# A change to a kernel

A Trainium2 kernel in raw Bass. Each change is traced through the code before it is run; then its result is given, and at the end why.

## The inputs

From the reference program:

~~~python
kernel_name = 'mk_flamingo_gated_d4_seqx_r8_059d29'
~~~

The reference program's inputs, by name, type and shape:

~~~text
x: float32 [16, 128, 128]
ctx_1024: float32 [16, 128, 128]
mask_BxS2_bk0: bool [16, 128]
mask_BxSxS2_ik1: int32 [16, 128, 128]
g_xattn: float32 [4]
g_ffn: float32 [4]
L0_xattn_wq: float32 [128, 128]
L0_xattn_wk: float32 [128, 128]
L0_xattn_wv: float32 [128, 128]
L0_xattn_wo: float32 [128, 128]
L0_ffn_router_w: float32 [8, 128]
L0_ffn_router_b: float32 [8]
L0_ffn_expert_w: float32 [8, 128, 128]
L0_ffn_expert_b: float32 [8, 128]
L1_xattn_Wq: float32 [1024, 128]
L1_xattn_Wk: float32 [1024, 128]
L1_xattn_Wv: float32 [1024, 128]
L1_xattn_Wu: float32 [128, 1024]
L1_xattn_bu: float32 [128]
L1_xattn_qn_w: float32 [64]
L1_xattn_qn_b: float32 [64]
L1_xattn_kn_w: float32 [64]
L1_xattn_kn_b: float32 [64]
L1_ffn_Wr: float32 [128, 8]
L1_ffn_br: float32 [8]
L1_ffn_W_up: float32 [4, 128, 341]
L1_ffn_b_up: float32 [4, 341]
L1_ffn_W_down: float32 [8, 341, 128]
L1_ffn_b_down: float32 [8, 128]
L2_xattn_Wq: float32 [128, 1024]
L2_xattn_Wkv: float32 [128, 2048]
L2_xattn_Wout: float32 [1024, 128]
L2_xattn_b_out: float32 [128]
L2_ffn_gate_w1: float32 [128, 128]
L2_ffn_gate_b1: float32 [128]
L2_ffn_gate_w2: float32 [8, 128]
L2_ffn_gate_b2: float32 [8]
L2_ffn_W1: float32 [512, 128]
L2_ffn_b1: float32 [512]
L2_ffn_W2: float32 [128, 512]
L2_ffn_b2: float32 [128]
L2_ffn_TW1: float32 [8, 512, 128]
L2_ffn_Tb1: float32 [8, 512]
L2_ffn_TW2: float32 [8, 128, 512]
L2_ffn_Tb2: float32 [8, 128]
L3_xattn_gamma: float32 [128]
L3_xattn_beta: float32 [128]
L3_ffn_Wq: float32 [128, 128]
L3_ffn_Wk: float32 [128, 128]
L3_ffn_Wv: float32 [128, 128]
L3_ffn_Wo: float32 [128, 128]
L3_ffn_bo: float32 [128]
L3_ffn_Wr: float32 [128, 8]
L3_ffn_We1: float32 [8, 128, 512]
L3_ffn_be1: float32 [8, 512]
L3_ffn_We2: float32 [8, 512, 128]
L3_ffn_be2: float32 [8, 128]
L3_ffn_ln1_g: float32 [128]
L3_ffn_ln1_b: float32 [128]
L3_ffn_ln2_g: float32 [128]
L3_ffn_ln2_b: float32 [128]
~~~

## The kernel

This version passes the check below. Parts that the changes do not touch are left out, as marked.

~~~python
from contextlib import ExitStack
import numpy as np
import concourse.bass as bass
from concourse import mybir
F32 = mybir.dt.float32
I32 = mybir.dt.int32
U32 = mybir.dt.uint32
U8 = mybir.dt.uint8
BF16 = mybir.dt.bfloat16
ALU = mybir.AluOpType
ACT = mybir.ActivationFunctionType
AX = mybir.AxisListType
B, S, D = 16, 128, 128
H = 16
# ... lines 15 to 17 left out
TOP = 4
LOG_EXP = "natural_log_exp_and_others"
def await_count(engine, semaphore, count):
    engine.wait_ge(semaphore, count)
    if not isinstance(count, int):
        engine.nop(nofuse=True)
class Item:
    def __init__(self, turn, offset, unroll, total):
        self.turn, self.offset, self.unroll = turn, offset, unroll
        self.number = turn * unroll + offset
        self.alive = not isinstance(turn, int) or 0 <= self.number < total
# ... lines 29 to 37 left out
    def slot(self, buffers):
        return self.offset % buffers
    def part(self, parts):
        return self.turn * (self.unroll // parts) + self.offset // parts, self.offset % parts
    def older_than(self, k):
        return not isinstance(self.turn, int) or self.number >= k
# ... lines 44 to 55 left out
def col(tensor, index, width=128):
    if isinstance(index, int):
        return tensor[:, index * width:(index + 1) * width]
    return tensor[:, bass.ds(index * width, width)]
class Norm:
    def __init__(self, nc, ctx, name, shared, eps=EPS):
        self.nc, self.k, self.eps = nc, shared, eps
        sem = lambda what: nc.alloc_semaphore(f"{name}_norm_{what}")
# ... lines 64 to 66 left out
        self.stats = ctx.enter_context(nc.sbuf_tensor(f"{name}_stats", [128, 2, 8], F32))
# ... lines 68 to 93 left out
    def transpose(self, pe, item, out):
        await_count(pe, self.normed, item.number + 1)
        pe.transpose(out, self.xn[:, item.slot(2), :], self.k.ident[:, :]).then_inc(self.turned, 1)
# ... lines 97 to 99 left out
def stage_input_norm(nc, k):
    with ExitStack() as ctx:
        sem = lambda what: nc.alloc_semaphore(f"in_{what}")
        stats = ctx.enter_context(nc.sbuf_tensor("in_stats", [128, B, 6], F32))
        moments = ctx.enter_context(nc.sbuf_tensor("in_moments", [128, B, 2], F32))
# ... lines 105 to 134 left out
def stage_correlation(nc, k):
    with ExitStack() as ctx:
        sem = lambda what: nc.alloc_semaphore(f"cor_{what}")
        sb = lambda what, shape, dt=F32: ctx.enter_context(nc.sbuf_tensor(f"cor_{what}", shape, dt))
# ... lines 139 to 144 left out
        copied, spectra, spectra_kept = sem("copied"), sem("spectra"), sem("spectra_kept")
# ... lines 146 to 250 left out
        rows = sb("rows", [128, B * 8])
        chain, exp_ready, shifted = sem("chain"), sem("exp_ready"), sem("shifted")
        with nc.Block(no_gpsimd_drain=True) as block:
            @block.vector
            def _(dve):
# ... lines 256 to 261 left out
                w3 = w[:, :].rearrange("p (b i) -> p b i", i=TOP)
# ... lines 263 to 282 left out
        moments, stats = sb("moments", [128, B, 2]), sb("stats", [128, B, 6])
# ... lines 284 to 286 left out
        v_bank, mix_bank, g_bank, y_bank = k.ps[0:2], k.ps[2:4], k.ps[4:6], k.ps[6:8]
# ... lines 288 to 374 left out
        last = dve.bn_aggr(moments[:, b, :], stats[:, b, :])
# ... lines 376 to 402 left out
def router_softmax(nc, k, name):
    with ExitStack() as ctx:
        top = ctx.enter_context(nc.sbuf_tensor(f"{name}_top", [128, B], F32))
        chain, shifted, exped = (nc.alloc_semaphore(f"{name}_{what}")
# ... lines 407 to 448 left out
def stage_experts_0(nc, k):
# ... lines 450 to 455 left out
        chain = nc.alloc_semaphore("e0_pick")
# ... lines 457 to 475 left out
    with ExitStack() as ctx:
        moments = ctx.enter_context(nc.sbuf_tensor("e0_moments", [128, B, 2], F32))
        add_experts_0(nc, k, moments)
        norm_pass(nc, k, "e0", moments)
def add_experts_0(nc, k, moments):
    with ExitStack() as ctx:
        sem = lambda what: nc.alloc_semaphore(f"e0_{what}")
        xs = ctx.enter_context(nc.sbuf_tensor("e0_xs", [128, 2, 2, D], F32))
        stats = ctx.enter_context(nc.sbuf_tensor("e0_stats", [128, B, 6], F32))
        staged, experts_done, summed = sem("staged"), sem("experts_done"), sem("summed")
        updated, sums_taken = sem("updated"), sem("sums_taken")
        scaled = ctx.enter_context(nc.sbuf_tensor("e0_scaled", [128, 2 * H * 64], F32))
# ... lines 488 to 547 left out
def stage_head_attention(nc, k, name, wq, wk, wv, wo, bias_row, gate, qk_norm=None, key_mask=None):
    W = 64
# ... lines 550 to 557 left out
    with ExitStack() as ctx:
        sem = lambda what: nc.alloc_semaphore(f"{name}_{what}")
        sb = lambda what, shape, dt=F32: ctx.enter_context(nc.sbuf_tensor(f"{name}_{what}", shape, dt))
        xs, cs, cv = sb("xs", [128, 2, D]), sb("cs", [128, 2, D]), sb("cv", [128, 2, D])
        qT, kD = sb("qT", [128, 2, 8 * 128]), sb("kD", [128, 2, 8, 2, 128])
        va, oT = sb("va", [128, 2, H, W + 1]), sb("oT", [128, 2, 8 * 128])
        shifted, probs, pT = sb("shifted", [128, 2, 512]), sb("probs", [128, 2, 512]), sb("pT", [128, 2, 512])
        mx, rec, on = sb("mx", [128, 2, 4]), sb("rec", [128, 2, 4]), sb("on", [128, 2, 256])
        if qk_norm is not None:
            sq, ssq, qn = sb("sq", [128, 512]), sb("ssq", [128, 2, 8]), sb("qn", [128, 2, 512])
        staged, v_staged, cleared = sem("staged"), sem("v_staged"), sem("cleared")
# ... lines 569 to 571 left out
        scored, maxed, subtracted, exped = sem("scored"), sem("maxed"), sem("subtracted"), sem("exped")
        p_turned, p_kept = sem("p_turned"), sem("p_kept")
        v_projected, v_kept, weighted = sem("v_projected"), sem("v_kept"), sem("weighted")
        inverted, o_normed, o_turned, o_kept = sem("inverted"), sem("o_normed"), sem("o_turned"), sem("o_kept")
        y_done = sem("y_done")
        norm = Norm(nc, ctx, name, k)
        score_bank, turn_bank = [k.ps[0], k.ps[1]], [k.ps[2], k.ps[3]]
        value_bank, project_bank, qkt_bank, out_bank = k.ps[4], k.ps[5], k.ps[6], k.ps[7]
# ... lines 580 to 596 left out
        def _(pe):
# ... lines 598 to 638 left out
            def scores(i):
# ... lines 640 to 643 left out
                bank = score_bank[i.slot(2)]
# ... lines 645 to 722 left out
        def _(act):
# ... lines 724 to 740 left out
            def keep_qk(i):
                m, (b, g), p = i.number, i.part(4), (i.offset // 4) % 2
                await_count(act, qk_turned if qk_norm is not None else qk_projected, m + 1)
                bank = qkt_bank if qk_norm is not None else project_bank
# ... lines 745 to 780 left out
            def exponentials(i):
# ... lines 782 to 785 left out
                act.activation(probs[:, p, :], shifted[:, p, :], ACT.Exp, scale=W ** -0.5).then_inc(exped, 1)
# ... lines 787 to 807 left out
        def _(dve):
            def head_sums(i):
# ... lines 810 to 812 left out
                dve.tensor_reduce(ssq[:, i.slot(2), :], sq[:, :].rearrange("p (h w) -> p h w", w=W), AX.X,
                                  ALU.add).then_inc(ssq_ready, 1)
            o = value_bank[:, 0:4 * (W + 1)].rearrange("p (h w) -> p h w", h=4)
            def invert_sums(i):
                m, p = i.number, i.slot(2)
                await_count(dve, weighted, m + 1)
                dve.reciprocal(rec[:, p, :], o[:, :, W:W + 1].rearrange("p h w -> p (h w)")).then_inc(inverted, 1)
            def normalise_o(i):
                m, p = i.number, i.slot(2)
                await_count(dve, inverted, m + 1)
                if i.older_than(2):
                    await_count(dve, o_turned, m - 1)
                dve.tensor_tensor(on[:, p, :].rearrange("p (h w) -> p h w", h=4), o[:, :, 0:W],
                                  rec[:, p, :].unsqueeze(2).to_broadcast([128, 4, W]),
                                  ALU.mult).then_inc(o_normed, 1)
# ... lines 828 to 836 left out
            def maxima(i):
                await_count(dve, scored, i.number + 1)
                dve.tensor_reduce(mx[:, i.slot(2), :], score_bank[i.slot(2)][:, :].rearrange("p (h s) -> p h s", h=4),
                                  AX.X, ALU.max).then_inc(maxed, 1)
            def subtract(i):
# ... lines 842 to 845 left out
                dve.tensor_tensor(shifted[:, p, :].rearrange("p (h s) -> p h s", h=4),
                                  score_bank[p][:, :].rearrange("p (h s) -> p h s", h=4),
                                  mx[:, p, :].unsqueeze(2).to_broadcast([128, 4, S]),
                                  ALU.subtract).then_inc(subtracted, 1)
# ... lines 850 to 871 left out
def batch_of(item):
    return Item(item.turn, item.offset // 4, item.unroll // 4, B)
def centre_projections(act, k, halves, means, meaned):
    W, HEADS = 64, 2 * H
# ... lines 876 to 898 left out
def choose_tokens(nc, k, early):
# ... lines 900 to 903 left out
    with ExitStack() as ctx:
        sem = lambda what: nc.alloc_semaphore(f"choice_{what}")
        sb = lambda what, shape, dt=F32: ctx.enter_context(nc.sbuf_tensor(f"choice_{what}", shape, dt))
        floor, cand = sb("floor", [128, E], I32), sb("cand", [128, TRIED + 1, E], I32)
        above = sb("above", [128, B, TRIED, E], BF16)
        ones_bf = sb("ones", [128, 128], BF16)
# ... lines 910 to 914 left out
        chain, compared, counted, split, ranked = (sem("chain"), sem("compared"), sem("counted"), sem("split"),
                                                   sem("ranked"))
        with nc.Block(no_gpsimd_drain=True) as block:
            @block.vector
            def _(dve):
# ... lines 920 to 953 left out
                for reach in (1, 2, 4, 8):
                    dve.wait_ge(chain, done)
                    dve.tensor_tensor(sums[:, 1 - p, 1 + reach:, :], sums[:, p, 1 + reach:, :],
                                      sums[:, p, 1:B + 1 - reach, :], ALU.add).then_inc(chain, 1)
# ... lines 958 to 960 left out
                dve.tensor_tensor(rank[:, :, :], sums[:, p, 0:B, :],
                                  k.ps[3][:, 0:B * E].rearrange("p (b e) -> p b e", e=E), ALU.add).then_inc(chain, 1)
                dve.tensor_reduce(left[:, :], k.ps[1][:, 0:B * E].rearrange("p (b e) -> p e b", e=E), AX.X,
                                  ALU.add).then_inc(chain, 1)
                dve.wait_ge(chain, done + 2)
                dve.tensor_scalar(left[:, :], left[:, :], -1.0, float(CAP), ALU.mult, ALU.add).then_inc(chain, 1)
# ... lines 967 to 972 left out
                dve.tensor_tensor(rank[:, :, :], rank[:, :, :], over[:, :, :], ALU.add).then_inc(chain, 1)
# ... lines 974 to 1003 left out
def expert_quads(nc, k, name, groups, blocks, per_group, up, up_bias, down, function, finish_of, wait_for,
# ... lines 1005 to 1011 left out
    with ExitStack() as ctx:
        sem = lambda what: nc.alloc_semaphore(f"{name}_{what}")
        hidden = ctx.enter_context(nc.sbuf_tensor(f"{name}_hidden", [128, 2, NB, 512], F32))
        up_done, hidden_ready, down_done, added = (sem("up_done"), sem("hidden_ready"), sem("down_done"),
                                                   sem("added"))
        finish = finish_of(ctx)
        block = ctx.enter_context(nc.Block(no_gpsimd_drain=True))
        UPS = 3 if NB == 3 else 2
        up_bank, down_bank, turn_bank = k.ps[0:UPS], k.ps[3:7], k.ps[7]
# ... lines 1021 to 1030 left out
        def _(pe):
            for w in wait_for:
                pe.wait_ge(k.loaded[w], 16)
            def body(at):
                i = at(0)
                if i.alive and not is_ready(i):
                    m, (q, g) = i.number, i.part(groups)
                    for f, rows in enumerate(blocks):
# ... lines 1039 to 1041 left out
                        bank = up_bank_of(i, f)
# ... lines 1043 to 1045 left out
                if i.alive:
# ... lines 1047 to 1050 left out
                    for j in range(4):
                        if i.older_than(1):
                            await_count(pe, added, m * ADDS - ADDS + (j + 1) * per_group)
# ... lines 1054 to 1074 left out
        def _(dve):
            def body(at):
                i = at(1)
                if i.alive:
                    m, (q, g) = i.number, i.part(groups)
                    for j in range(4):
                        await_count(dve, down_done, m * 4 + j + 1)
                        total = col(k.XN, 4 * q + j)
                        for e in range(per_group):
                            n = m * ADDS + j * per_group + e
                            if e:
                                await_count(dve, added, n)
                            elif i.older_than(1):
                                await_count(dve, added, n - ADDS + per_group)
                            dve.scalar_tensor_tensor(
                                out=total, in0=down_bank[j][:, e * D:(e + 1) * D],
                                scalar=gate_column(k, 4 * q + j, g * per_group + e), in1=total,
                                op0=ALU.mult, op1=ALU.add).then_inc(added, 1)
                finish.vector(dve, batch_at(at), turn_bank, added, ADDS * groups)
            sweep(dve, 4 * groups, groups, finish.depth * pace + FINISH, body)
class UpdateFinish:
    depth = 0
    def __init__(self, nc, ctx, k, name, moments, gate):
        self.k, self.moments, self.gate = k, moments, gate
        sem = lambda what: nc.alloc_semaphore(f"{name}_{what}")
        self.updated, self.summed, self.spread, self.noted = sem("updated"), sem("summed"), sem("spread"), sem("noted")
        self.stats = ctx.enter_context(nc.sbuf_tensor(f"{name}_stats", [128, 8], F32))
# ... lines 1102 to 1105 left out
    def vector(self, dve, batch, bank, added, per_quad):
# ... lines 1107 to 1111 left out
        await_count(dve, added, q * per_quad + per_quad)
        dve.scalar_tensor_tensor(out=x, in0=col(self.k.XN, n), scalar=self.k.tg[:, self.gate:self.gate + 1], in1=x,
                                 op0=ALU.mult, op1=ALU.add).then_inc(self.updated, 1)
# ... lines 1115 to 1117 left out
        dve.bn_stats(self.stats[:, 0:6], x).then_inc(self.summed, 1)
        await_count(dve, self.summed, n + 1)
        dve.bn_aggr(self.stats[:, 6:8], self.stats[:, 0:6]).then_inc(self.spread, 1)
        await_count(dve, self.spread, n + 1)
        dve.tensor_copy(col(self.moments[:, :, :].rearrange("p b m -> p (b m)"), n, 2),
                        self.stats[:, 6:8]).then_inc(self.noted, 1)
def stage_experts_1(nc, k):
# ... lines 1125 to 1130 left out
    with ExitStack() as ctx:
        moments = ctx.enter_context(nc.sbuf_tensor("e1_moments", [128, B, 2], F32))
# ... lines 1133 to 1141 left out
def norm_pass(nc, k, name, moments):
    with ExitStack() as ctx:
        logged, rstd, normed, turned = (nc.alloc_semaphore(f"{name}_pass_{what}") for what in (
            "logged", "rstd", "normed", "turned"))
        block = ctx.enter_context(nc.Block(no_gpsimd_drain=True))
        bank = k.ps[0:4]
# ... lines 1148 to 1169 left out
def stage_modulated_mlp(nc, k):
    F, NM, J = 512, E + 1, 8
    R = NM * J
    CHUNKS, PER_CHUNK = 8, 4
    BANKS = CHUNKS * PER_CHUNK
    with ExitStack() as ctx:
        sem = lambda what: nc.alloc_semaphore(f"mod_{what}")
        sb = lambda what, shape, dt=F32: ctx.enter_context(nc.sbuf_tensor(f"mod_{what}", shape, dt))
# ... lines 1178 to 1187 left out
        def load_chunk(sp, n):
            rows = k.mod_weights[n * 4 * R:(n + 1) * 4 * R, :]
            sp.dma_start(slots[n % 5].rearrange("p (r f) -> p r f", r=4),
                         rows.rearrange("(r p) f -> p r f", p=R)).then_inc(loaded[n], 16)
        with nc.Block(no_gpsimd_drain=True) as block:
# ... lines 1193 to 1213 left out
            def _(act):
# ... lines 1215 to 1227 left out
                act.activation(column_bias[:, :], k.ps[5][:, 0:4 * B], ACT.Copy).then_inc(biases_kept, 1)
# ... lines 1229 to 1243 left out
        stats, moments = sb("stats", [128, 2, 8]), sb("moments", [128, B, 2])
# ... lines 1245 to 1256 left out
        with nc.Block(no_gpsimd_drain=True) as block:
# ... lines 1258 to 1315 left out
            def _(act):
                for n in range(0, BANKS, 2):
                    act.wait_ge(mixed, n + 1)
                    act.activation(rows_of(n), bank_of(n), ACT.Copy).then_inc(kept_act, 1)
                def keep_w2(n):
# ... lines 1321 to 1323 left out
                    act.activation(w2[:, n % 2, :], k.ps[6 + n % 2][:, :], ACT.Copy).then_inc(w2_ready, 1)
# ... lines 1325 to 1341 left out
            def _(dve):
# ... lines 1343 to 1352 left out
                for n in range(B):
                    if n + 2 < B:
                        keep_w1(n + 2)
                    x, p = col(k.X, n), n % 2
                    dve.wait_ge(y_done, n + 1)
                    dve.scalar_tensor_tensor(out=x, in0=k.ps[2 + p][:, 0:128], scalar=k.tg[:, 6:7], in1=x,
                                             op0=ALU.mult, op1=ALU.add).then_inc(updated, 1)
                    dve.wait_ge(updated, n + 1)
                    dve.bn_stats(stats[:, p, 0:6], x).then_inc(summed, 1)
                    dve.wait_ge(summed, n + 1)
                    dve.bn_aggr(moments[:, n, :], stats[:, p, 0:6]).then_inc(spread, 1)
        norm_pass(nc, k, "mod", moments)
def stage_masked_attention(nc, k):
    NEG = -9e15
    with ExitStack() as ctx:
        sem = lambda what: nc.alloc_semaphore(f"single_{what}")
        sb = lambda what, shape, dt=F32: ctx.enter_context(nc.sbuf_tensor(f"single_{what}", shape, dt))
# ... lines 1370 to 1372 left out
        o, stats, x_stats = sb("o", [128, 2, 512]), sb("stats", [128, 4, 6]), sb("x_stats", [128, B, 6])
        spread, moments = sb("spread", [128, 2, 4, 2]), sb("moments", [128, B, 2])
        marked, opened, scaled, based = sem("marked"), sem("opened"), sem("scaled"), sem("based")
        summed, x_summed, updated = sem("summed"), sem("x_summed"), sem("updated")
        scored, chain, shifted, exped = sem("scored"), sem("chain"), sem("shifted"), sem("exped")
        turned, kept, weighted, varied, logged, rstd = (sem(w) for w in ("turned", "kept", "weighted", "varied",
                                                                         "logged", "rstd"))
        with nc.Block(no_gpsimd_drain=True) as block:
# ... lines 1381 to 1385 left out
            def _(pool):
                pool.wait_ge(k.loaded["mask_ik1"], 16)
                for q in range(4):
                    if q:
                        pool.wait_ge(opened, 2 * q)
                    if q >= 2:
                        pool.wait_ge(shifted, q - 1)
# ... lines 1393 to 1396 left out
                    pool.tensor_scalar(open_key[:, q % 2, :], hidden_key[:, :], -1.0, 1.0, ALU.mult,
                                       ALU.add).then_inc(opened, 1)
                    if q == 1:
                        pool.wait_ge(scaled, 1)
                        for n in range(4):
                            x = k.X[:, n * 512:(n + 1) * 512].rearrange("p (b d) -> p b d", b=4)
                            pool.tensor_tensor(x, x, k.affine3(1).unsqueeze(1).to_broadcast([128, 4, D]),
                                               ALU.add).then_inc(based, 1)
            @block.tensor
            def _(pe):
                for q in range(4):
                    for j in range(4):
                        b = 4 * q + j
                        last = pe.matmul(k.ps[q][:, j * 128:(j + 1) * 128], k.XNT[:, b * 128:(b + 1) * 128],
                                         k.ctxT[:, b * 128:(b + 1) * 128], start=True, stop=True)
                    last.then_inc(scored, 1)
                for q in range(4):
# ... lines 1414 to 1416 left out
                    for j in range(4):
                        last = pe.transpose(k.ps[4 + q % 2][:, j * 128:(j + 1) * 128],
                                            probs[:, q % 2, j * 128:(j + 1) * 128], k.ident)
# ... lines 1420 to 1429 left out
            def _(act):
                act.preload_act_table_set(LOG_EXP)
                for q in range(4):
                    act.wait_ge(shifted, q + 1)
# ... lines 1434 to 1439 left out
                    act.activation(pT[:, q % 2, :], k.ps[4 + q % 2][:, :], ACT.Copy).then_inc(kept, 1)
# ... lines 1441 to 1446 left out
            def _(dve):
# ... lines 1448 to 1456 left out
                def softmax_rows(q):
                    p, l = q % 2, logits[:, q % 2, :]
                    dve.wait_ge(scored, q + 1)
# ... lines 1460 to 1464 left out
                    link(dve.tensor_tensor(l, l, fill[:, p, :], ALU.add))
                    link(dve.tensor_reduce(mx[:, p, :], four(l), AX.X, ALU.max))
                    dve.tensor_tensor(four(l), four(l), wide(mx[:, p, :]), ALU.subtract).then_inc(shifted, 1)
                def output(q):
                    p = q % 2
                    dve.wait_ge(exped, q + 1)
                    link(dve.tensor_reduce(rec[:, p, :], four(probs[:, p, :]), AX.X, ALU.add))
# ... lines 1472 to 1474 left out
                    for j in range(4):
                        dve.bn_stats(stats[:, j, :], o[:, p, j * 128:(j + 1) * 128]).then_inc(summed, 1)
                    for j in range(4):
                        dve.wait_ge(summed, 4 * q + j + 1)
                        dve.bn_aggr(spread[:, p, j, :], stats[:, j, :]).then_inc(varied, 1)
                def add(q):
                    p, x = q % 2, k.X[:, q * 512:(q + 1) * 512]
# ... lines 1482 to 1484 left out
                    for j in range(4):
                        tj = o[:, p, j * 128:(j + 1) * 128]
                        last = dve.tensor_scalar(tj, tj, spread[:, p, j, 0:1], spread[:, p, j, 1:2], ALU.subtract,
                                                 ALU.mult)
                    link(last)
                    link(dve.tensor_tensor(four(t), four(t), k.affine3(0).unsqueeze(1).to_broadcast([128, 4, D]),
                                           ALU.mult))
                    dve.wait_ge(based, q + 1)
                    dve.tensor_tensor(x, x, t, ALU.add).then_inc(updated, 1)
                    dve.wait_ge(updated, q + 1)
                    take_moments(dve, k, q, x_stats, moments, x_summed)
                dve.wait_ge(k.loaded["affine3"], 16)
                dve.tensor_scalar(k.affine3(0), k.affine3(0), k.tg[:, 3:4], None, ALU.mult)
                dve.tensor_scalar(k.affine3(1), k.affine3(1), k.tg[:, 3:4], None, ALU.mult).then_inc(scaled, 1)
                softmax_rows(0)
                softmax_rows(1)
                for q in range(4):
                    output(q)
                    if q + 2 < 4:
                        softmax_rows(q + 2)
                    if q:
                        add(q - 1)
                add(3)
        norm_pass(nc, k, "single", moments)
# ... lines 1509 to 1533 stand in the diff
            pool.memset(va[:, :, :, W:W + 1], 1.0).then_inc(cleared, 1)
            def body(at):
                i = at(PROJECT)
                if i.alive and i.offset % 4 == 0:
                    b = batch_of(i)
                    if b.older_than(2):
# ... lines 1540 to 1553 stand in the diff
            for w in ("w3", "bias3", "small3"):
                pe.wait_ge(k.loaded[w], 16)
            def body(at):
                i = at(TURN_OUT)
# ... lines 1558 to 1564 stand in the diff
                    n, p = b.number, b.slot(2)
# ... lines 1566 to 1600 stand in the diff
                i = at(TURN_P)
                if i.alive:
                    m, p = i.number, i.slot(2)
                    await_count(pe, exped, m + 1)
                    if i.older_than(2):
                        await_count(pe, p_kept, m - 1)
                    for j in range(4):
                        last = pe.transpose(turn_bank[p][:, j * 128:(j + 1) * 128],
                                            probs[:, p, j * 128:(j + 1) * 128], k.ident)
                    last.then_inc(p_turned, 1)
                i = at(OUT)
# ... lines 1612 to 1619 stand in the diff
        def _(act):
            act.preload_act_table_set(LOG_EXP)
            def body(at):
                i = at(EXP)
                if i.alive:
                    m, p = i.number, i.slot(2)
                    await_count(act, subtracted, m + 1)
                    if i.older_than(2):
                        await_count(act, p_turned, m - 1)
                    act.activation(probs[:, p, :], shifted[:, p, :], ACT.Exp, scale=W ** -0.5).then_inc(exped, 1)
                i = at(KEEP_QKV)
                if i.alive and i.offset % 4 == 0:
                    b = batch_of(i)
                    n, p = b.number, b.slot(2)
# ... lines 1634 to 1640 stand in the diff
                    act.activation(qT[:, p, :], project_bank[:, 0:128], ACT.Copy)
                    act.activation(kT[:, p, :], project_bank[:, 128:256], ACT.Copy)
                    act.activation(va[:, p, :, 0:W], project_bank[:, 256:384].rearrange("p (h w) -> p h w", w=W),
                                   ACT.Copy).then_inc(qkv_kept, 1)
                i = at(NORMALISE)
                if i.alive and i.offset % 4 == 3:
                    b, v = batch_of(i), stats[:, 7:8]
                    await_count(act, spread, b.number + 1)
                    act.activation(v, v, ACT.Ln, bias=k.eps5[:, 1:2]).then_inc(logged, 1)
                    await_count(act, logged, b.number + 1)
                    act.activation(v, v, ACT.Exp, scale=-0.5).then_inc(rstd, 1)
                i = at(TURN_O)
                if i.alive and i.offset % 4 == 3:
                    b = batch_of(i)
# ... lines 1655 to 1661 stand in the diff
                    await_count(act, p_turned, m + 1)
                    if i.older_than(2):
                        await_count(act, weighted, m - 1)
                    act.activation(pT[:, p, :], turn_bank[p][:, :], ACT.Copy).then_inc(p_kept, 1)
# ... lines 1666 to 1703 stand in the diff
                    if b.older_than(1):
                        await_count(dve, o_turned, n)
                    dve.tensor_tensor(on[:, :].rearrange("p (h w) -> p h w", h=H), o[:, :, 0:W],
                                      rec[:, :].unsqueeze(2).to_broadcast([128, H, W]), ALU.mult).then_inc(o_normed, 1)
                i = at(SCORE)
                if i.alive:
                    m, p = i.number, i.slot(2)
# ... lines 1711 to 1724 stand in the diff
                    dve.bn_aggr(stats[:, 6:8], stats[:, 0:6]).then_inc(spread, 1)
            sweep(dve, G, 8, TURN_OUT, body)
def choose_two(nc, k):
    with ExitStack() as ctx:
        sb = lambda what, shape: ctx.enter_context(nc.sbuf_tensor(f"two_{what}", shape, F32))
        best, first = sb("best", [128, 2, B]), sb("first", [128, B])
        hot, rest = sb("hot", [128, 2, B, E]), sb("rest", [128, B, E])
        weight = sb("weight", [128, 2, B])
        chain, shifted, exped = (nc.alloc_semaphore(f"two_{w}") for w in ("chain", "shifted", "exped"))
        block = ctx.enter_context(nc.Block(no_gpsimd_drain=True))
        wide = [128, B, E]
        @block.vector
        def _(dve):
            links = [0]
            def link(instruction):
                links[0] += 1
                instruction.then_inc(chain, 1)
                dve.wait_ge(chain, links[0])
            def pick(n, source):
                link(dve.tensor_reduce(best[:, n, :], source, AX.X, ALU.max))
                link(dve.tensor_tensor(hot[:, n], source, best[:, n, :].unsqueeze(2).to_broadcast(wide), ALU.is_equal))
                link(dve.tensor_tensor(hot[:, n], hot[:, n], k.down8.unsqueeze(1).to_broadcast(wide), ALU.mult))
                link(dve.tensor_reduce(first[:, :], hot[:, n], AX.X, ALU.max))
# ... lines 1748 to 1750 left out
            link(dve.scalar_tensor_tensor(out=rest[:, :, :], in0=hot[:, 0], scalar=-2.0, in1=k.logits[:, :, :],
                                          op0=ALU.mult, op1=ALU.add))
            pick(1, rest[:, :, :])
            link(dve.tensor_tensor(weight[:, 0, :], best[:, 0, :], best[:, 0, :], ALU.subtract))
            dve.tensor_tensor(weight[:, 1, :], best[:, 1, :], best[:, 0, :], ALU.subtract).then_inc(shifted, 1)
            dve.wait_ge(exped, 1)
            link(dve.tensor_tensor(first[:, :], weight[:, 0, :], weight[:, 1, :], ALU.add))
# ... lines 1758 to 1761 left out
            dve.tensor_tensor(k.gate[:, :, :], hot[:, 0], hot[:, 1], ALU.add)
        @block.scalar
        def _(act):
            act.wait_ge(shifted, 1)
            act.activation(weight[:, :, :], weight[:, :, :], ACT.Exp).then_inc(exped, 1)
class SumFinish:
    depth = 0
    def __init__(self, nc, ctx, k, moments):
        self.k, self.moments = k, moments
        sem = lambda what: nc.alloc_semaphore(f"last_{what}")
        self.joined, self.summed, self.spread, self.noted = sem("joined"), sem("summed"), sem("spread"), sem("noted")
        self.stats = ctx.enter_context(nc.sbuf_tensor("last_stats", [128, 8], F32))
    def tensor(self, pe, batch, bank):
# ... lines 1775 to 1777 left out
    def vector(self, dve, batch, bank, added, per_quad):
# ... lines 1779 to 1781 left out
        n, (q, _) = b.number, b.part(4)
        total = col(self.k.XN, n)
        await_count(dve, added, q * per_quad + per_quad)
        dve.tensor_tensor(total, total, col(self.k.out1, n), ALU.add).then_inc(self.joined, 1)
# ... lines 1786 to 1788 left out
        dve.bn_stats(self.stats[:, 0:6], total).then_inc(self.summed, 1)
        await_count(dve, self.summed, n + 1)
        dve.bn_aggr(self.stats[:, 6:8], self.stats[:, 0:6]).then_inc(self.spread, 1)
        await_count(dve, self.spread, n + 1)
        dve.tensor_copy(col(self.moments[:, :, :].rearrange("p b m -> p (b m)"), n, 2),
                        self.stats[:, 6:8]).then_inc(self.noted, 1)
def stage_experts_3(nc, k):
# ... lines 1796 to 1800 left out
    with ExitStack() as ctx:
        moments = ctx.enter_context(nc.sbuf_tensor("last_moments", [128, B, 2], F32))
# ... lines 1803 to 1809 left out
        chain, logged, rstd, shifts, normed, scaled, base = (nc.alloc_semaphore(f"final_{w}") for w in (
            "chain", "logged", "rstd", "shifts", "normed", "scaled", "base"))
        stored = nc.alloc_semaphore("stored")
        ready = nc.alloc_semaphore("output_ready")
        with nc.Block(no_gpsimd_drain=True) as block:
            @block.scalar
            def _(act):
# ... lines 1817 to 1822 left out
                for b in range(B):
                    act.activation(col(k.XN, b), col(k.XN, b), ACT.Identity, scale=moments[:, b, 1:2],
                                   bias=shrunk[:, b, 0:1]).then_inc(normed, 1)
            @block.vector
            def _(dve):
                dve.wait_ge(k.loaded["affine3"], 16)
                dve.tensor_scalar(k.affine3(4), k.affine3(4), k.tg[:, 7:8], None, ALU.mult).then_inc(scaled, 1)
                dve.tensor_scalar(k.affine3(5), k.affine3(5), k.tg[:, 7:8], None, ALU.mult).then_inc(scaled, 1)
                dve.wait_ge(scaled, 2)
# ... lines 1832 to 1834 left out
                for q in range(4):
                    dve.tensor_tensor(four(k.X, q), four(k.X, q), k.affine3(5).unsqueeze(1).to_broadcast(wide),
                                      ALU.add).then_inc(base, 1)
# ... lines 1838 to 1841 left out
                for q in range(4):
                    dve.wait_ge(normed, 4 * q + 4)
                    dve.tensor_tensor(four(k.XN, q), four(k.XN, q), k.affine3(4).unsqueeze(1).to_broadcast(wide),
# ... lines 1845 to 1847 left out
                    dve.tensor_tensor(four(k.X, q), four(k.X, q), four(k.XN, q), ALU.add).then_inc(ready, 1)
            @block.sync
            def _(sp):
                for q in range(4):
                    sp.wait_ge(ready, q + 1)
                    sp.dma_start(k.out[:, q * 512:(q + 1) * 512], k.X[:, q * 512:(q + 1) * 512]).then_inc(stored, 16)
# ... lines 1854 to 1856 left out
def flamingo_layers(nc, dram, out):
    k = Shared()
    with ExitStack() as ctx:
        def sb(name, shape, dt=F32):
            return ctx.enter_context(nc.sbuf_tensor(name, shape, dt))
        def sem(name):
            return nc.alloc_semaphore(name)
        k.ps = [ctx.enter_context(nc.psum_tensor(f"bank{i}", [128, BANK], F32)) for i in range(8)]
        k.X, k.XN, k.XNT = sb("X", [128, B * D]), sb("XN", [128, B * D]), sb("XNT", [128, B * D])
# ... lines 1866 to 1868 left out
        k.ident, k.hmask, k.iota8, k.cmod = consts[:, 0:128], consts[:, 128:144], consts[:, 144:152], consts[:, 152:153]
        k.ones, k.before, k.jmask = consts[:, 153:281], consts[:, 281:409], consts[:, 409:417]
# ... lines 1871 to 1880 left out
        k.gateT, k.bias_blocks = sb("gateT", [128, S]), sb("bias_blocks", [128, B * D])
# ... lines 1882 to 1886 left out
        k.w3, k.bias3 = sb("w3", [128, 512]), sb("bias3", [1, 128])
        affine3, k.small3 = sb("affine3", [128, 6 * D]), sb("small3", [128, 168])
        k.affine3 = lambda n: affine3[:, n * D:(n + 1) * D]
        k.mask_ik1 = sb("mask_ik1", [128, B * S], I32)
        k.out1, k.out = k.ctx, out
# ... lines 1892 to 1909 left out
        for first, last in SEMAPHORE_GROUPS:
# ... lines 1911 to 1998 left out
~~~

## The check

Each version is built for the chip and then run in the instruction-level simulator with its race detector on. The run must end, and the outputs must be finite and agree with the reference within bounds. A version can fail by a data race, a semaphore race, a deadlock, NaN or inf, wrong values, a read of memory that it has not written, or a refusal by the build. The simulator fills memory that was never written with NaN and refuses most reads of bytes that still belong to an earlier tile.

## Change 1, to the kernel above

~~~diff
--- before.py
+++ after.py
@@ -1509,25 +1509,28 @@
 def stage_block_attention(nc, k):
     G, W = B * 4, 8
     PROJECT, KEEP_QKV, BLOCKS, SCORE, EXP, TURN_P, VALUES, NORM_O, TURN_O, OUT, ADD, NORMALISE, KEEP, TURN_OUT = \
-        0, 1, 4, 3, 5, 5, 6, 6, 7, 7, 7, 8, 9, 10
+        0, 1, 2, 3, 5, 5, 6, 6, 7, 7, 7, 8, 9, 10
+    AFFINE = 9
     with ExitStack() as ctx:
         sem = lambda what: nc.alloc_semaphore(f"blk_{what}")
         sb = lambda what, shape, dt=F32: ctx.enter_context(nc.sbuf_tensor(f"blk_{what}", shape, dt))
         xs, qT, kT = sb("xs", [128, 2, D]), sb("qT", [128, 2, S]), sb("kT", [128, 2, S])
-        kD, va = sb("kD", [128, 2, H, S]), sb("va", [128, 2, H, W + 1])
+        kD, va = sb("kD", [128, 2, 4, S]), sb("va", [128, 2, H, W + 1])
+        own, scaled = sb("own", [128, 4]), sb("scaled", [128, 2, D])
         shifted, probs, pT = sb("shifted", [128, 2, 512]), sb("probs", [128, 2, 512]), sb("pT", [128, 2, 512])
         mx, rec = sb("mx", [128, 2, 4]), sb("rec", [128, H])
         on, oT = sb("on", [128, D]), sb("oT", [128, D])
         r1, stats, out = sb("r1", [128, D]), sb("stats", [128, 8]), sb("out", [128, 2, D])
-        staged, cleared = sem("staged"), sem("cleared")
+        staged, cleared, own_ready = sem("staged"), sem("cleared"), sem("own_ready")
         projected, qkv_kept, k_spread = sem("projected"), sem("qkv_kept"), sem("k_spread")
         scored, maxed, subtracted, exped = sem("scored"), sem("maxed"), sem("subtracted"), sem("exped")
         p_turned, p_kept, weighted, inverted = sem("p_turned"), sem("p_kept"), sem("weighted"), sem("inverted")
         o_normed, o_turned, o_kept, y_done = sem("o_normed"), sem("o_turned"), sem("o_kept"), sem("y_done")
         added, summed, spread, logged, rstd = (sem(w) for w in ("added", "summed", "spread", "logged", "rstd"))
-        chain, out_ready, out_turned, out_kept = sem("chain"), sem("out_ready"), sem("out_turned"), sem("out_kept")
-        score_bank, turn_bank, value_bank = k.ps[0:2], k.ps[2:4], k.ps[4:6]
-        project_bank, side_bank = k.ps[6], k.ps[7]
+        chain, scaled_ready, copied = sem("chain"), sem("scaled_ready"), sem("copied")
+        out_ready, out_turned, out_kept = sem("out_ready"), sem("out_turned"), sem("out_kept")
+        score_bank, turn_bank, value_bank, project_bank = k.ps[0:4], k.ps[4:6], k.ps[6], k.ps[7]
+        turned_out = y_bank = project_bank[:, 384:512]
         block = ctx.enter_context(nc.Block(no_gpsimd_drain=True))
         @block.gpsimd
         def _(pool):
@@ -1540,14 +1543,29 @@
                         await_count(pool, projected, b.number - 1)
                     pool.tensor_copy(xs[:, b.slot(2), :], col(k.XNT, b.number)).then_inc(staged, 1)
                 i = at(BLOCKS)
-                if i.alive:
-                    (b, g), p = i.part(4), (i.offset // 4) % 2
-                    await_count(pool, qkv_kept, b + 1)
-                    if i.older_than(8):
-                        await_count(pool, scored, i.number - 7)
-                    pool.tensor_tensor(kD[:, p, 4 * g:4 * g + 4, :], kT[:, p, :].unsqueeze(1).to_broadcast([128, 4, S]),
-                                       k.hmask[:, 4 * g:4 * g + 4].unsqueeze(2).to_broadcast([128, 4, S]),
-                                       ALU.mult).then_inc(k_spread, 1)
+                if i.alive and i.offset % 4 == 0:
+                    b = batch_of(i)
+                    n, p = b.number, b.slot(2)
+                    await_count(pool, qkv_kept, n + 1)
+                    if b.older_than(2):
+                        await_count(pool, scored, 4 * n - 4)
+                    elif n == 0:
+                        pool.wait_ge(own_ready, 1)
+                    pool.tensor_tensor(kD[:, p, :, :], kT[:, p, :].unsqueeze(1).to_broadcast([128, 4, S]),
+                                       own[:, :].unsqueeze(2).to_broadcast([128, 4, S]), ALU.mult).then_inc(k_spread, 1)
+                i = at(AFFINE)
+                if i.alive and i.offset % 4 == 3:
+                    b = batch_of(i)
+                    n, p = b.number, b.slot(2)
+                    await_count(pool, scaled_ready, n + 1)
+                    if b.older_than(2):
+                        await_count(pool, out_turned, n - 1)
+                        await_count(pool, copied, n - 1)
+                    pool.tensor_tensor(out[:, p, :], scaled[:, p, :], k.affine3(2), ALU.mult).then_inc(chain, 1)
+                    await_count(pool, chain, n + 1)
+                    pool.tensor_tensor(out[:, p, :], out[:, p, :], k.affine3(3), ALU.add).then_inc(out_ready, 1)
+                    await_count(pool, out_ready, n + 1)
+                    pool.tensor_copy(col(k.out1, n), out[:, p, :]).then_inc(copied, 1)
             sweep(pool, G, 8, TURN_OUT, body)
         @block.tensor
         def _(pe):
@@ -1558,7 +1576,8 @@
                 if i.alive and i.offset % 4 == 3:
                     b = batch_of(i)
                     await_count(pe, out_ready, b.number + 1)
-                    pe.transpose(side_bank[:, 256:384], out[:, b.slot(2), :], k.ident).then_inc(out_turned, 1)
+                    await_count(pe, qkv_kept, min(b.number + 4, B) if isinstance(b.number, int) else b.number + 4)
+                    pe.transpose(turned_out, out[:, b.slot(2), :], k.ident).then_inc(out_turned, 1)
                 i = at(PROJECT)
                 if i.alive and i.offset % 4 == 0:
                     b = batch_of(i)
@@ -1566,35 +1585,39 @@
                     await_count(pe, staged, n + 1)
                     if b.older_than(1):
                         await_count(pe, qkv_kept, n)
+                    if b.older_than(3):
+                        await_count(pe, added, n - 2)
                     pe.matmul(project_bank[:, 0:128], k.w3[:, 0:128], xs[:, p, :], start=True, stop=True)
                     pe.matmul(project_bank[:, 128:256], k.w3[:, 128:256], xs[:, p, :], start=True, stop=True)
                     pe.matmul(project_bank[:, 256:384], xs[:, p, :], k.w3[:, 256:384], start=True,
                               stop=True).then_inc(projected, 1)
                 i = at(SCORE)
-                if i.alive:
+                if i.alive and i.offset % 2 == 0:
                     m, (b, g), p = i.number, i.part(4), (i.offset // 4) % 2
-                    await_count(pe, k_spread, m + 1)
-                    if i.older_than(2):
-                        await_count(pe, subtracted, m - 1)
-                    pe.matmul(score_bank[i.slot(2)][:, :], qT[:, p, :],
-                              kD[:, p, 4 * g:4 * g + 4, :].rearrange("p h s -> p (h s)"), start=True,
-                              stop=True).then_inc(scored, 1)
+                    await_count(pe, k_spread, b + 1)
+                    if i.older_than(4):
+                        await_count(pe, subtracted, m - 2)
+                    for r in (g, g + 1):
+                        rows = slice(32 * r, 32 * r + 32)
+                        pe.matmul(score_bank[r][:, :], qT[rows, p, :],
+                                  kD[rows, p, :, :].rearrange("p h s -> p (h s)"), start=True,
+                                  stop=True).then_inc(scored, 1)
                 i = at(TURN_O)
                 if i.alive and i.offset % 4 == 3:
                     b = batch_of(i)
                     await_count(pe, o_normed, b.number + 1)
                     if b.older_than(1):
                         await_count(pe, out_kept, b.number)
-                    pe.transpose(side_bank[:, 0:128], on[:, :], k.ident).then_inc(o_turned, 1)
+                    pe.transpose(y_bank, on[:, :], k.ident).then_inc(o_turned, 1)
                 i = at(VALUES)
                 if i.alive:
                     m, (b, g), p = i.number, i.part(4), (i.offset // 4) % 2
                     await_count(pe, p_kept, m + 1)
-                    if g == 0 and i.older_than(8):
-                        await_count(pe, o_normed, b - 1)
+                    if g == 0 and i.older_than(4):
+                        await_count(pe, o_normed, b)
                     for j in range(4):
                         h = 4 * g + j
-                        last = pe.matmul(value_bank[p][:, h * (W + 1):(h + 1) * (W + 1)],
+                        last = pe.matmul(value_bank[:, h * (W + 1):(h + 1) * (W + 1)],
                                          pT[:, i.slot(2), j * 128:(j + 1) * 128], va[:, p, h, :],
                                          start=True, stop=True)
                     last.then_inc(weighted, 1)
@@ -1612,8 +1635,8 @@
                 if i.alive and i.offset % 4 == 3:
                     b = batch_of(i)
                     await_count(pe, o_kept, b.number + 1)
-                    pe.matmul(side_bank[:, 128:256], k.ones[0:1, :], k.bias3[0:1, :], start=True, stop=False)
-                    pe.matmul(side_bank[:, 128:256], oT[:, :], k.w3[:, 384:512], start=False,
+                    pe.matmul(y_bank, k.ones[0:1, :], k.bias3[0:1, :], start=True, stop=False)
+                    pe.matmul(y_bank, oT[:, :], k.w3[:, 384:512], start=False,
                               stop=True).then_inc(y_done, 1)
             sweep(pe, G, 8, TURN_OUT, body)
         @block.scalar
@@ -1634,7 +1657,7 @@
                     await_count(act, projected, n + 1)
                     if b.older_than(2):
                         await_count(act, scored, 4 * n - 4)
-                        await_count(act, k_spread, 4 * n - 4)
+                        await_count(act, k_spread, n - 1)
                         await_count(act, weighted, 4 * n - 4)
                     elif n == 0:
                         act.wait_ge(cleared, 1)
@@ -1655,7 +1678,7 @@
                     await_count(act, o_turned, b.number + 1)
                     if b.older_than(1):
                         await_count(act, y_done, b.number)
-                    act.activation(oT[:, :], side_bank[:, 0:128], ACT.Copy).then_inc(o_kept, 1)
+                    act.activation(oT[:, :], y_bank, ACT.Copy).then_inc(o_kept, 1)
                 i = at(TURN_P)
                 if i.alive:
                     m, p = i.number, i.slot(2)
@@ -1666,38 +1689,33 @@
             sweep(act, G, 8, TURN_OUT, body)
         @block.vector
         def _(dve):
+            dve.tensor_reduce(own[:, :], k.hmask.rearrange("p (r j) -> p j r", j=4), AX.X, ALU.add).then_inc(own_ready, 1)
             def body(at):
                 i = at(SCORE)
                 if i.alive:
                     m, p = i.number, i.slot(2)
-                    bank = score_bank[p][:, :].rearrange("p (h s) -> p h s", h=4)
-                    await_count(dve, scored, m + 1)
+                    bank = score_bank[i.offset % 4][:, :].rearrange("p (h s) -> p h s", h=4)
+                    await_count(dve, scored, m + 2 - i.offset % 2)
                     dve.tensor_reduce(mx[:, p, :], bank, AX.X, ALU.max).then_inc(maxed, 1)
                 i = at(KEEP)
                 if i.alive and i.offset % 4 == 3:
                     n = batch_of(i).number
                     await_count(dve, out_turned, n + 1)
-                    dve.tensor_scalar(col(k.XNT, n), side_bank[:, 256:384], 1.0, None, ALU.mult).then_inc(out_kept, 1)
+                    dve.tensor_scalar(col(k.XNT, n), turned_out, 1.0, None, ALU.mult).then_inc(out_kept, 1)
                 i = at(NORMALISE)
                 if i.alive and i.offset % 4 == 3:
                     b = batch_of(i)
                     n, p = b.number, b.slot(2)
                     await_count(dve, rstd, n + 1)
-                    dve.tensor_scalar(r1[:, :], r1[:, :], stats[:, 6:7], stats[:, 7:8], ALU.subtract,
-                                      ALU.mult).then_inc(chain, 1)
-                    await_count(dve, chain, 3 * n + 1)
-                    dve.tensor_tensor(r1[:, :], r1[:, :], k.affine3(2), ALU.mult).then_inc(chain, 1)
-                    await_count(dve, chain, 3 * n + 2)
                     if b.older_than(2):
-                        await_count(dve, out_turned, n - 1)
-                    dve.tensor_tensor(out[:, p, :], r1[:, :], k.affine3(3), ALU.add).then_inc(out_ready, 1)
-                    await_count(dve, out_ready, n + 1)
-                    dve.tensor_scalar(col(k.out1, n), out[:, p, :], 1.0, None, ALU.mult).then_inc(chain, 1)
+                        await_count(dve, out_ready, n - 1)
+                    dve.tensor_scalar(scaled[:, p, :], r1[:, :], stats[:, 6:7], stats[:, 7:8], ALU.subtract,
+                                      ALU.mult).then_inc(scaled_ready, 1)
                 i = at(NORM_O)
                 if i.alive and i.offset % 4 == 3:
                     b = batch_of(i)
                     n = b.number
-                    o = value_bank[b.slot(2)][:, 0:H * (W + 1)].rearrange("p (h w) -> p h w", h=H)
+                    o = value_bank[:, 0:H * (W + 1)].rearrange("p (h w) -> p h w", h=H)
                     await_count(dve, weighted, 4 * n + 4)
                     dve.reciprocal(rec[:, :], o[:, :, W:W + 1].rearrange("p h w -> p (h w)")).then_inc(inverted, 1)
                     await_count(dve, inverted, n + 1)
@@ -1711,14 +1729,14 @@
                     await_count(dve, maxed, m + 1)
                     if i.older_than(2):
                         await_count(dve, exped, m - 1)
-                    dve.tensor_tensor(shifted[:, p, :].rearrange("p (h s) -> p h s", h=4), score_bank[p][:, :].rearrange("p (h s) -> p h s", h=4),
+                    dve.tensor_tensor(shifted[:, p, :].rearrange("p (h s) -> p h s", h=4), score_bank[i.offset % 4][:, :].rearrange("p (h s) -> p h s", h=4),
                                       mx[:, p, :].unsqueeze(2).to_broadcast([128, 4, S]),
                                       ALU.subtract).then_inc(subtracted, 1)
                 i = at(ADD)
                 if i.alive and i.offset % 4 == 3:
                     n = batch_of(i).number
                     await_count(dve, y_done, n + 1)
-                    dve.tensor_tensor(r1[:, :], side_bank[:, 128:256], col(k.XN, n), ALU.add).then_inc(added, 1)
+                    dve.tensor_tensor(r1[:, :], y_bank, col(k.XN, n), ALU.add).then_inc(added, 1)
                     await_count(dve, added, n + 1)
                     dve.bn_stats(stats[:, 0:6], r1[:, :]).then_inc(summed, 1)
                     await_count(dve, summed, n + 1)
~~~

### Trace

1. The hunks in order:
 - Constants: `BLOCKS` goes 4 to 2 and `AFFINE = 9` is new. `kD` shrinks to [128, 2, 4, S]. `own` and `scaled` are new, as are semaphores `own_ready`, `scaled_ready`, `copied`. Banks: score 0-3, turn 4-5, value 6, project 7. `turned_out` and `y_bank` are both columns 384:512 of bank 7.
 - Pool: `BLOCKS` runs once per batch. `AFFINE` takes the affine work and the copy to `out1`.
 - PE: `TURN_OUT` gains a wait on `qkv_kept`, and `PROJECT` a wait on `added`. `SCORE` does two 32-row matmuls on even offsets. `TURN_O` and `OUT` move to `y_bank`, `VALUES` to one bank.
 - ACT: the `k_spread` count becomes n - 1, and `oT` comes from `y_bank`.
 - DVE: `own` is reduced from `hmask`, score banks go by `offset % 4`, and `NORMALISE` only produces `scaled`. `KEEP`, `ADD` and `NORM_O` read the new places.

2. Stage arithmetic. The body of `sweep` is left out, but `at(stage)` with `PROJECT` = 0 and depth `TURN_OUT` is a skewed pipeline: at step t, `at(s)` is item t - s. The 14 names map to PROJECT 0, KEEP_QKV 1, BLOCKS 2, SCORE 3, EXP 5, TURN_P 5, VALUES 6, NORM_O 6, TURN_O/OUT/ADD 7, NORMALISE 8, KEEP 9, TURN_OUT 10. Once-per-batch parts at `offset % 4 == 3` use item 4n+3.

3. `own`. It reduces `k.hmask`, 16 columns viewed as p j r with j=4, to [128, 4], which matches the output. Pool waits `own_ready` at n == 0 before its first read. For the grouped matmul to be right, `own[p, j]` must be the mask for head 4*(p//32)+j. With W = 8 and H = 16, partition p belongs to head p//8, so the sum over r keeps that head's j and rows 32r:32r+32 hold heads 4r..4r+3. The algebra closes.

4. `SCORE` matmuls. Operands `qT[rows, p, :]` and `kD[rows, p, :, :]` both start at partition 32r, K = 32, output 512 fp32 columns, one bank. Different row tiles write banks r and r+1, different banks, which avoids the collision that the Trainium skill's PSUM page gives for row tiles sharing a bank. Legal.

5. `SCORE` counts. Batch 0: items 0 and 1 at PE step 3, `scored` 1 and 2. DVE waits `m + 2 - offset % 2`: m=0 gives 2, m=1 gives 2, m=2 gives 4. Reuse of banks 0 and 1 at m=4 waits `subtracted` 2, which covers items 0 and 1. m=6 waits 4, items 2 and 3. Closed.

6. `kD` reuse. Batch 2 waits `scored` 4*2-4 = 4, all of batch 0. ACT overwrites `kT` slot 0 at n=2 after `k_spread` >= 1, batch 0's spread. Closed.

7. Pool `AFFINE`. Batch n runs at step 4n+12, waits `scaled_ready` n+1 (DVE step 4n+11) and writes `out`. Reuse waits `out_turned` n-1 and `copied` n-1. DVE reuses `scaled[p]` after `out_ready` n-1, so after batch n-2's reads. `chain` is incremented once per batch, matching n+1. `r1` is rewritten by `ADD` on the same DVE queue after `NORMALISE` read it; the next `ADD` is 3 steps later with several instructions between. Closed.

8. `VALUES`. With one bank, g == 0 of batch b waits `o_normed` b. Batch 1's item 4 is at PE step 10, and DVE does `NORM_O` of batch 0 at its step 9 after `weighted` 4 from PE step 9. DVE's step 9 begins with maxima of item 6, `scored` >= 8, issued by PE step 9 before its `VALUES`. No cycle.

9. Bank 7 in time, first batch. PE writes batch 2's projection at step 8, and ACT reads columns 0:384 in `KEEP_QKV` at its step 9. PE `TURN_O` of batch 0 is at step 10 and writes 384:512 of the same bank after `o_normed` 1. Does anything order it after `qkv_kept` 3? `o_normed` 1 follows `weighted` 4, and so does ACT's `KEEP_QKV` of batch 2 (`weighted, 4*2-4`), but neither follows the other. PE's step 9 `TURN_P` waits `exped` 5 and `p_kept` 3, and ACT issues both before the keep. So the two are unordered, with disjoint bytes in one bank. The PSUM page counts bank and quadrant, so an actual overlap would be a collision. DVE still has scores to work through before `NORM_O`, so in time the keep may well be over first. Possible, not certain.

10. `PROJECT` of batch 3, PE step 12: waits `qkv_kept` 3 and `added` 1. ACT's keep of batch 2 needs `scored` 4, `k_spread` 1 and `weighted` 4, all issued by PE step 9. `added` 1 is DVE step 10 after `y_done` 1, PE step 10. Both arrive, and `projected` reaches 4.

11. The new wait in `TURN_OUT`, batch 0, item 3, PE step 13:
 `await_count(pe, qkv_kept, min(b.number + 4, B) ...)` gives `qkv_kept` >= 4.
 The fourth increment is ACT's `KEEP_QKV` of batch 3, n = 3, which is `older_than(2)` and so waits `scored` >= 8, `k_spread` >= 2 and `await_count(act, weighted, 4 * n - 4)`, that is `weighted` >= 8.
 `weighted` gets one increment per item, from `last.then_inc(weighted, 1)` in `VALUES`. The eighth is item 7, which runs at PE step 7 + 6 = 13.

12. Could item 7's `VALUES` precede the wait inside step 13? The PE body begins with `i = at(TURN_OUT)`, then `PROJECT`, `SCORE`, `TURN_O`, `VALUES`, `TURN_P`, `OUT`. `VALUES` stands after `TURN_OUT`. Through step 12 PE has issued `VALUES` for items 0..6, so `weighted` is at most 7. PE waits for `qkv_kept` 4, ACT waits for `weighted` 8, and only PE, further down the same queue, can supply it. Waits are taken in the queue's program order, so nothing later on PE can release it.

13. Is the count an artefact of the first trips? For general n, `TURN_OUT` at step 4n+13 needs the keep of batch n+3, which needs `weighted` 4(n+3)-4 = 4n+8. That is `VALUES` of item 4n+7, also at step 4n+13. The cycle has no slack at any n up to 12, where the target is 16. At 13 to 15 the cap keeps it at 16, already behind. Before the change `TURN_OUT` waited only for `out_ready`, so the ACT wait on `weighted` was harmless.

14. Do the other waits of step 13 arrive? `out_ready` 1 comes from Pool step 12 and needs only DVE step 11, so PE does reach the `qkv_kept` wait. DVE then sits in `KEEP` on `out_turned` 1, and everything else drains and stops.

15. Weighing. The cycle of steps 11 to 13 is met on every schedule at the first `TURN_OUT`. The unordered sharing of bank 7 in step 9 comes slightly earlier in the program, but it is a conflict only if the detector judges by bank order or the accesses overlap in time. The forecast is a hang, with the bank conflict as the second candidate.

Verdict before the run: it deadlocks (chance of passing: 4 in 100).

### Result

The version failed with a data race.

~~~text
PsumBankConflict: PSUM bank conflict (core 0): PE WRITE(bank7) and the earlier Activation READ(bank7) both use PSUM bank 7, partitions 0-31, and nothing orders them: the earlier instruction is Activation instruction #1329 and engine PE is only synchronized with Activation instructions through #1326.
Prior Instruction I-11662 : ACT Activation out=[dt.float32@blk_va_set:[[288, 128], [9, 16], [1, 8]]] in=[dt.float32@bank7_set+256:[[512, 128], [1, 128]], 0, 1, 0] func=ActivationFunctionType.Copy  update:S[blk_qkv_kept]++1
Current Instruction I-11077 :  PE Matmult wait:S[blk_o_normed]>=1 out=[dt.float32@bank7_set+384:[[512, 128], [1, 128]]] in=[dt.float32@consts_set:[[417, 128], [1, 128]], dt.float32@blk_on_set:[[128, 128], [1, 128]]] start_tensor_calc=True stop_tensor_calc=True is_transpose=True tile_size=(128, 128) tile_position=(0, 0)  update:S[blk_o_turned]++1
~~~

## Trying a fix

Step 9 found this race: ACT #1329 is the keep of a projection from `bank7` (`update:S[blk_qkv_kept]`), and the PE transpose into `y_bank` waits only `blk_o_normed` >= 1. `TURN_O` needs `qkv_kept` n + 3. The deadlock of steps 11 to 13 stands behind it, so `TURN_OUT` must follow `VALUES`.

~~~diff
--- before.py
+++ after.py
@@ -1568,4 +1568,5 @@
                     pool.tensor_copy(col(k.out1, n), out[:, p, :]).then_inc(copied, 1)
             sweep(pool, G, 8, TURN_OUT, body)
+            pool.wait_ge(copied, B)
         @block.tensor
         def _(pe):
@@ -1573,10 +1574,4 @@
                 pe.wait_ge(k.loaded[w], 16)
             def body(at):
-                i = at(TURN_OUT)
-                if i.alive and i.offset % 4 == 3:
-                    b = batch_of(i)
-                    await_count(pe, out_ready, b.number + 1)
-                    await_count(pe, qkv_kept, min(b.number + 4, B) if isinstance(b.number, int) else b.number + 4)
-                    pe.transpose(turned_out, out[:, b.slot(2), :], k.ident).then_inc(out_turned, 1)
                 i = at(PROJECT)
                 if i.alive and i.offset % 4 == 0:
@@ -1609,4 +1604,5 @@
                     if b.older_than(1):
                         await_count(pe, out_kept, b.number)
+                    await_count(pe, qkv_kept, min(b.number + 3, B) if isinstance(b.number, int) else b.number + 3)
                     pe.transpose(y_bank, on[:, :], k.ident).then_inc(o_turned, 1)
                 i = at(VALUES)
@@ -1639,4 +1635,10 @@
                     pe.matmul(y_bank, oT[:, :], k.w3[:, 384:512], start=False,
                               stop=True).then_inc(y_done, 1)
+                i = at(TURN_OUT)
+                if i.alive and i.offset % 4 == 3:
+                    b = batch_of(i)
+                    await_count(pe, out_ready, b.number + 1)
+                    await_count(pe, qkv_kept, min(b.number + 4, B) if isinstance(b.number, int) else b.number + 4)
+                    pe.transpose(turned_out, out[:, b.slot(2), :], k.ident).then_inc(out_turned, 1)
             sweep(pe, G, 8, TURN_OUT, body)
         @block.scalar
~~~

`TURN_O` of batch n now follows the keep of batch n + 2, whose last need, `weighted` 4n + 4, is issued one PE step earlier. `TURN_OUT` waits for `qkv_kept` n + 4 only after item 4n + 7's `VALUES`, so the cycle opens. The final `copied` wait covers the last two Pool copies, in a block opened with `no_gpsimd_drain=True`. The left-out `sweep` and wrong values remain the risks; a pass is likely. Chance of passing: 80 in 100.

The patched version passed the check.

The run confirms that both faults are gone in the simulator; the patched version was not run on a chip. The patch cures the fault: `TURN_O` waits for the keep, and `TURN_OUT` stands below `VALUES`. The new `TURN_O` wait is needed only at batch 0, since `out_kept` already implies it later. `pool.wait_ge(copied, B)` adds order at the end of the Pool queue, and no run shows that it was needed.

## Why change 1 failed

The Trainium skill's PSUM page has the deciding rule: two engines on one bank and quadrant need an order between them even where their columns differ. Before the change `TURN_O` wrote `side_bank`, a bank apart from `project_bank`.

In the failing version only batch 0 lacks the order, because `if b.older_than(1)` skips `out_kept` there. For later batches `out_kept` n follows a `TURN_OUT` that waited `qkv_kept` n + 3.

The second fault's rule is queue order: a wait cannot be met by an increment that stands below it in the same queue. The wait for `qkv_kept` n + 4 needs `weighted` 4n + 8, so it has to stand below item 4n + 7's `VALUES`.

A chip could be harmed: an ACT read overlapping a TensorE write in one bank and quadrant raises `PSUM_COLLISION` and can return wrong data. Whether they overlap in time was not run.

The trace in hindsight. Step 9 found the exact pair and showed it unordered, then closed with "Possible, not certain". Step 15 put it second, as a conflict "only if the detector judges by bank order or the accesses overlap in time". That let likely timing weigh against a missing order. The PSUM page's rule is by bank and quadrant, and the missing wait for batch 0 is printed. The fault lies at PE step 10, before the hang at step 13.

The cycle of steps 11 to 13 recounts correctly. No run shows the hang itself, because the race was reported first. The patched version moves the block and passes, which fits the cycle without testing it alone.

Step 7 closed the reuse of `r1` on "several instructions between", which is distance rather than a wait. The printed waits do order it: the `ADD` of batch n + 1 waits `y_done`, whose `TURN_O` waited `out_kept` n + 1, which follows `out_turned`, `out_ready` and `scaled_ready` n + 1.

To carry over. When a change packs another stage's output into columns of a bank that a second engine still reads or writes, check the first batch separately, where `older_than` drops the wait that orders later batches. Treat a missing order as failing before any hang that comes later in the sweep.
